# A change to a kernel

A Trainium2 kernel in raw Bass. Each change is traced through the code before it is run; then its result is given, and at the end why.

## The inputs

The reference program's inputs, by name, type and shape:

~~~text
x: float32 [2, 1024, 256]
ctx_1024: float32 [2, 77, 256]
mask_BxSxS2_ik1: int32 [2, 1024, 77]
L0_attn_Wq: float32 [256, 256]
L0_attn_Wk: float32 [256, 256]
L0_attn_Wv: float32 [256, 256]
L0_attn_rel_table: float32 [511, 16]
L0_attn_gamma: float32 [256]
L0_attn_beta: float32 [256]
L0_xattn_Wq: float32 [16, 256, 16]
L0_xattn_Wk: float32 [16, 256, 16]
L0_xattn_Wv: float32 [16, 256, 16]
L0_xattn_Wu: float32 [256, 256]
L0_xattn_bu: float32 [256]
L0_ffn_W1: float32 [8, 256, 1024]
L0_ffn_b1: float32 [8, 1024]
L0_ffn_W2: float32 [8, 1024, 256]
L0_ffn_b2: float32 [8, 256]
L0_ffn_gate_W: float32 [256, 8]
L0_ffn_shared_W: float32 [256, 256]
L0_ffn_shared_b: float32 [256]
L0_ffn_gamma: float32 [256]
L0_ffn_beta: float32 [256]
~~~

## The kernel

This version passes the check below. Parts that the changes do not touch are left out, as marked.

~~~python
from contextlib import ExitStack
import numpy as np
import concourse.bass as bass
from concourse import mybir
F32 = mybir.dt.float32
BF16 = mybir.dt.bfloat16
I32 = mybir.dt.int32
U32 = mybir.dt.uint32
ALU = mybir.AluOpType
ACT = mybir.ActivationFunctionType
AX = mybir.AxisListType
P = 128
B, S, D, H = 2, 1024, 256, 16
DH = D // H
NT = B * S // P
CP = S // P
KC = D // P
HG = 4
# ... lines 19 to 29 left out
EXPERTS, HID = 8, 1024
SLOT_TILES = 2 * NT + EXPERTS - 1
REGION_TILES = 2 * 1024 // P
ROW_TILES = EXPERTS * REGION_TILES + SLOT_TILES - 2 * NT
# ... lines 34 to 36 left out
ROUNDS = ((0, 2), (2, 5), (5, 8), (8, 11), (11, 14), (14, 16))
SURE = (2 * NT - 2) // 2
PAIRS = (SLOT_TILES - 3) // 2
CHUNK = 4
ARENA = 651 * 64
DX = D + 4
LATE_DMAS = 4 + 1 + 2 * B + 6 + 6
W2_AT, SGW_AT, X_AT, ACC_AT = (n * 256 for n in (256, 520, 529, 587))
def dims(ap, *free):
    return bass.AP(ap.tensor, ap.offset, [list(ap.ap[0])] + [list(f) for f in free])
def decoder_layer(nc, x, ctx_in, mask, wq, wk, wv, rel_rows, attn_g, attn_b, xwq, xwk, xwv, xwu, xbu,
                  w1, b1, w2, b2, gate_w, shared_w, shared_b, ffn_g, ffn_b, consts, out):
    scope = ExitStack()
    def sb(name, shape, dt=F32):
        return scope.enter_context(nc.sbuf_tensor(name, shape, dt))
    def sem(name):
        return scope.enter_context(nc.semaphore(name))
    with scope:
# ... lines 55 to 61 stand in the diff
        xh = xh_tag[:, :, 0:D]
        ident = sb("ident", [P, P])
        stats = sb("stats", [P, NT, 6])
        mv = sb("mv", [P, NT, 2])
        rstd = sb("rstd", [P, NT])
        shift = sb("shift", [P, NT])
        root_s, root_t = sb("root_s", [P, CP]), sb("root_t", [P, CP])
        rows_sb = sb("rows_sb", [P, 6, D])
        attn_g_sb, attn_b_sb, xbu_sb, shared_b_sb, ffn_g_sb, ffn_b_sb = (rows_sb[:, i, :] for i in range(6))
        slot = sb("slot", [P, 2, NT], U32)
        route_c = sb("route_c", [P, EXPERTS * (NT + 1 + EXPERTS + 1 + SLOT_TILES)])
        before = sb("before", [P, P], BF16)
        ones = sb("ones", [P, P], BF16)
        tile_expert = sb("tile_expert", [P, SLOT_TILES], I32)
        tile_row = sb("tile_row", [P, SLOT_TILES], I32)
        run = sb("run", [P, PAIRS - SURE], I32)[:, :]
# ... lines 78 to 94 left out
        tiles_of, base, ends = (sb(n, [P, EXPERTS])[:, :] for n in ("tiles_of", "base", "ends"))
# ... lines 96 to 102 left out
        ended = arena[:, SGW_AT // 4:SGW_AT // 4 + SLOT_TILES * EXPERTS].rearrange("p (j e) -> p j e", e=EXPERTS)
        last_f = arena[:, X_AT // 4 + 970:X_AT // 4 + 971]
        ended_x = arena[:, X_AT // 4:X_AT // 4 + SLOT_TILES * EXPERTS].rearrange("p (j e) -> p j e", e=EXPERTS)
        full = arena[:, X_AT // 4 + 512:X_AT // 4 + 512 + EXPERTS * NT].rearrange("p (e j) -> p e j", e=EXPERTS)
        ended_n, ended_w, rowf = (arena[:, X_AT // 4 + 768 + 64 * n:X_AT // 4 + 768 + 64 * n + SLOT_TILES] for n in range(3))
# ... lines 108 to 110 left out
            def take(self, shape, dt=F32):
                n = int(np.prod(shape[1:])) * mybir.dt.size(dt) // 4
                ap = arena[0:shape[0], self.at:self.at + n]
                self.at += n
                assert self.at <= ARENA, self.at
                ap = ap if dt == F32 else ap.bitcast(dt)
                names = "abcde"[:len(shape) - 1]
                sizes = dict(zip(names, shape[1:]))
                return ap.rearrange(f"p ({' '.join(names)}) -> p {' '.join(names)}", **sizes)
        r = Region(0)
        wq_sb, wk_sb, wv_sb = (r.take([P, KC, D]) for _ in range(3))
# ... lines 122 to 126 left out
        v_grp = [r.take([P, NKT, HG, 32]) for _ in range(B)]
# ... lines 128 to 142 left out
        q_stk[0], k_stk[0] = (r.take([P, HG, S], BF16)[0:STK] for _ in range(2))
# ... lines 144 to 150 left out
        xwq_sb, xwu_sb = (r.take([P, KC, D]) for _ in range(2))
# ... lines 152 to 156 left out
        xwk_sb, xwv_sb = (r.take([P, KC, D]) for _ in range(2))
# ... lines 158 to 160 left out
        zeros = zeros_tag[:, 0:D]
# ... lines 162 to 174 left out
        logits, hit, cand, lg2, pos = (r.take([P, CHUNK, EXPERTS]) for _ in range(5))
# ... lines 176 to 189 left out
        sgw_sb = Region(SGW_AT).take([P, KC, D + EXPERTS])
        r = Region(X_AT)
        xs_in = r.take([P, 2, DX])
        xs_t = r.take([P, 2, KC, P])
        y_sb = r.take([P, 2, D])
        b2_row = r.take([P, 2, D])
# ... lines 196 to 204 stand in the diff
        xh_flat = xh_tag[:, :, :].rearrange("p t f -> p (t f)")
        b1_row = xh_flat[:, 0:2 * HID].rearrange("p (a n) -> p a n", a=2)
        hid = xh_flat[:, 2 * HID:3 * HID]
        hid_t = xh_flat[:, 3 * HID:4 * HID].rearrange("p (k n) -> p k n", k=HID // P)
        ps = scope.enter_context(nc.psum_tensor("ps", [P, 8, 512], F32))
        x_in = [sem(f"x_in{b}") for b in range(B)]
# ... lines 211 to 230 left out
        late_in, sums_zero, zeros_set, xs_zero, ids_set = sem("late_in"), sem("sums_zero"), sem("zeros_set"), sem("xs_zero"), sem("ids_set")
        x_shifted = sem("x_shifted")
# ... lines 233 to 237 left out
        gate_read, seen_ready, slot_ready, count_ps, sh_added, sums_set = (sem(n) for n in (
            "gate_read", "seen_ready", "slot_ready", "count_ps", "sh_added", "sums_set"))
        o2_ps, o2t_ready, u_ps, x2_added = sem("o2_ps"), sem("o2t_ready"), sem("u_ps"), sem("x2_added")
        w1_in, w2_in, sgw_in = sem("w1_in"), sem("w2_in"), sem("sgw_in")
        x3_ps, x3_ready, sg_ps, sg_read, sg_act, halved = (sem(n) for n in (
            "x3_ps", "x3_ready", "sg_ps", "sg_read", "sg_act", "halved"))
        pair_ready, both_ready, rank_ps, rank_read = (sem(n) for n in ("pair_ready", "both_ready", "rank_ps", "rank_read"))
        route_done, scattered = sem("route_done"), sem("scattered")
        xs_landed = [sem(f"xs_landed{i}") for i in range(2)]
        b1_landed = [sem(f"b1_landed{i}") for i in range(2)]
# ... lines 248 to 255 stand in the diff
        out_ready, out_done = sem("out_ready"), sem("out_done")
        proj = ([(kind, m, n) for m in range(KC) for kind in "qk" for n in range(4)]
                + [("v", b, n) for b in range(B) for n in range(4)])
        qk_at = [c for c, (kind, _, _) in enumerate(proj) if kind != "v"]
        v_at = [c for c, (kind, _, _) in enumerate(proj) if kind == "v"]
        PB = 6
        block = scope.enter_context(nc.Block())
        def may_run(on, eng, i, body, counts):
            flag = on.alloc_register(f"run_{i}_{on.engine.name}")
            on.reg_load(flag, run[0:1, i - SURE:i - SURE + 1])
            with eng.If_ne(flag, 0):
                body(i)
            with eng.If_eq(flag, 0):
                for s, before_round, step in counts(i):
                    eng.wait_ge(s, before_round)
                    eng.sem_inc(s, step)
        def needed(on, eng, which):
            eng.wait_ge(flag_set, which + 1)
            flag = on.alloc_register(f"flag_{which}_{on.engine.name}")
# ... lines 275 to 277 left out
        def _(sp):
            for b in range(B):
                rows = x[b].rearrange("(a c o) f -> o a c f", c=CP, o=2)
                for o in range(2):
                    sp.dma_start(x_sb[64 * (1 - o):64 * (2 - o), CP * b:CP * (b + 1), :], rows[o]).then_inc(x_in[b], 16)
# ... lines 283 to 295 left out
            for b in range(B):
                rows = mask[b].rearrange("(a c o) t -> o a c t", c=CP, o=2)
                for o in range(2):
                    sp.dma_start(mask_sb[64 * (1 - o):64 * (2 - o), CP * b:CP * (b + 1), :], rows[o]).then_inc(late_in, 16)
            for i, row in enumerate((attn_g, attn_b, xbu, shared_b, ffn_g, ffn_b)):
# ... lines 301 to 305 left out
            for b in range(B):
                sp.dma_start(shift_dram[b].rearrange("c h (a s) -> (c h) a s", a=2),
                             zeros[0:3 * H, :].bitcast(BF16).unsqueeze(1).to_broadcast([3 * H, 2, 512])).then_inc(zero_out, 16)
            def load_block(g, b, landed, buf, blk):
                for stk, src, part in ((k_stk[buf], ks_dram, (0, 1, 2, 0, 1, 0)[blk]),
                                       (q_stk[buf], qs_dram, (0, 0, 0, 1, 1, 2)[blk])):
                    rows = src[b, part, bass.ds(64 * g, 64), :].rearrange("(h d) s -> d h s", h=HG)
                    sp.dma_start(stk[16 * blk:16 * blk + 16, :, :], rows).then_inc(landed, 16)
            def load_parts(g, b, landed, buf):
                for blk in range(6):
                    load_block(g, b, landed, buf, blk)
            for q, c in enumerate(qk_at):
# ... lines 318 to 321 left out
                first = len(qk_at) // 2 + 1
                if q == first:
                    for i in range(4):
                        sp.wait_ge(parts_out[i], 16 * (len(qk_at) // 8))
                if first <= q < first + 6:
                    load_block(0, 0, stk_in[0], 0, q - first)
# ... lines 328 to 347 left out
            def load_group(b, g, buf, parts_too=True):
                if parts_too:
                    load_parts(g, b, stk_in[buf], buf)
                sp.dma_start(q_stk[buf][96:99, :, :], shift_dram[b, :, bass.ds(HG * g, HG), :]).then_inc(stk_in[buf], 16)
            sp.wait_ge(zeros_set, 1)
            for g in range(NG):
# ... lines 354 to 356 left out
                if g == 0:
                    all_parts_out()
                if g >= 1:
                    for part in range(3 * g - 3, 3 * g):
                        n = ROW_TILES // 9
                        rows = xs_dram[n * P * part:n * P * (part + 1), :].rearrange("(t p) f -> p t f", p=P)
# ... lines 363 to 369 stand in the diff
                    sp.wait_ge(s_free, 2 * NKT * HG * i + (NKT * HG * (NG + o - 1) + 2))
                    load_group(1, g, o)
            def load_w1(e):
                sp.dma_start(w1_sb[:, e], w1[e].rearrange("(k p) n -> p k n", p=P)).then_inc(w1_in, 16)
            sp.wait_ge(att_done, B * NG)
            sp.dma_start(sgw_sb[:, :, 0:D], shared_w.rearrange("(k p) n -> p k n", p=P)).then_inc(sgw_in, 16)
# ... lines 376 to 398 left out
            def expert(j):
                return nc.sync.value_load(tile_expert[0:1, bass.ds(j, 1)], min_val=0, max_val=EXPERTS - 1)
            def slots_of(j):
                return bass.ds(nc.sync.value_load(tile_row[0:1, bass.ds(j, 1)], min_val=0, max_val=ROW_TILES - 1) * P, P)
            def load_rows(slots, buf):
                sp.dma_start(xs_in[:, buf, :], xs_dram[slots, :]).then_inc(xs_landed[buf], 16)
            def load_b1(e, buf):
                sp.dma_start(b1_row[:, buf, :], b1[bass.ds(e, 1), :].partition_broadcast(P)).then_inc(b1_landed[buf], 16)
            def load_b2(e, buf):
                sp.dma_start(b2_row[:, buf, :], b2[bass.ds(e, 1), :].partition_broadcast(P)).then_inc(b2_landed[buf], 16)
# ... lines 409 to 432 left out
            with sp.Fori(0, SURE) as i:
                round_sp(i)
            for i in range(SURE, PAIRS):
                may_run(nc.sync, sp, i, round_sp, lambda i: (
                    (xs_landed[0], 16 * (i + 2), 16), (xs_landed[1], 16 * (i + 1), 16),
                    (b1_landed[0], 16 * (i + 2), 16), (b1_landed[1], 16 * (i + 1), 16),
                    (b2_landed[0], 16 * (i + 1), 16), (b2_landed[1], 16 * (i + 1), 16)))
            final = nc.sync.value_load(last_tile[0:1, 0:1], min_val=2 * SURE + 2, max_val=SLOT_TILES - 1)
            e = expert(final)
            sp.wait_ge(y_ready, SLOT_TILES - 2)
            load_b2(e, 0)
            sums = sums_dram[0:NT * P, :].rearrange("(p t) f -> p t f", t=NT)
            sp.wait_ge(sums_set, 16 * (SLOT_TILES + 1))
            for n, (first, end) in enumerate(ROUNDS):
                sp.dma_start(y_in[:, first:end, :], sums[:, first:end, :]).then_inc(y_landed[n], 16)
            out_rows = out.rearrange("b (a c o) f -> b o a c f", c=CP, o=2)
            for n, (first, end) in enumerate(ROUNDS):
                sp.wait_ge(out_ready, n + 1)
                b = first // CP
                for o in range(2):
                    sp.dma_start(out_rows[b, o][:, first - CP * b:end - CP * b, :], x_sb[64 * (1 - o):64 * (2 - o), first:end, :])\
                        .then_inc(out_done, 16)
            sp.wait_ge(out_done, 16 * 2 * len(ROUNDS))
        @block.gpsimd
        def _(pool):
            nc.gpsimd.memset(zeros_tag, 0.0).then_inc(zeros_set, 1)
            pool.wait_ge(zeros_set, 1)
            nc.gpsimd.iota(zeros_tag[:, D:D + 1], [[0, 1]], base=NT * P, channel_multiplier=1,
                           allow_small_or_imprecise_dtypes=True).then_inc(ids_set, 1)
            nc.gpsimd.iota(xh_tag[:, :, D:D + 1], [[1, NT], [0, 1]], base=0, channel_multiplier=NT,
                           allow_small_or_imprecise_dtypes=True).then_inc(ids_set, 1)
# ... lines 464 to 474 left out
            nc.gpsimd.tensor_tensor(x_sb[:, :, :], x_sb[:, :, :], attn_b_sb.unsqueeze(1).to_broadcast([P, NT, D]),
                                    ALU.add).then_inc(x_shifted, 1)
# ... lines 477 to 498 left out
            def shift_batch(b, row):
                rows = x_sb[:, CP * b:CP * (b + 1), :]
                return nc.gpsimd.tensor_tensor(rows, rows, row.unsqueeze(1).to_broadcast([P, CP, D]), ALU.add)
            for b in range(B):
                pool.wait_ge(*((xh_ready, NT + CP), (second_ready, CP))[b])
                shift_batch(b, xbu_sb).then_inc(x_shifted, 1)
            pool.wait_ge(xs_zero, 16 * 9)
            for ch in range(NT // CHUNK):
                pool.wait_ge(slot_ready, ch + 1)
                for t in range(CHUNK * ch, CHUNK * (ch + 1)):
                    for k in range(2):
                        nc.gpsimd.indirect_dma_start(
                            out=xs_dram, out_offset=bass.IndirectOffsetOnAxis(ap=slot[:, k, t:t + 1], axis=0),
                            in_=xh_tag[:, t, :], in_offset=None).then_inc(scattered, 16)
                pool.wait_ge(sg_read, CHUNK * (ch + 1))
                rows = acc[:, CHUNK * ch:CHUNK * (ch + 1), :]
                nc.gpsimd.tensor_tensor(rows, rows, shared_b_sb.unsqueeze(1).to_broadcast([P, CHUNK, D]), ALU.add)\
                    .then_inc(sh_added, 1)
            pool.wait_ge(sg_act, NT // 4)
# ... lines 518 to 557 stand in the diff
            def sqrt_of_var(first, end):
                n_sqrt[0] += 1
                act.wait_ge(ln_var, n_sqrt[0])
                r = rstd[:, first:end]
                nc.scalar.activation(r, r, ACT.Sqrt).then_inc(ln_std, 1)
            def natural(b):
                act.wait_ge(xt_ready[b], CP // 2)
# ... lines 565 to 585 left out
            for c, (kind, m, n) in enumerate(proj):
# ... lines 587 to 630 left out
            for ch in range(NT // CHUNK):
# ... lines 632 to 635 left out
                for hg in range(NG):
                    for pr in range(2):
# ... lines 638 to 643 left out
                        if ch == 0 and (hg, pr) == (3, 0):
                            act.wait_ge(second_shift, 1)
                            for t in range(CP, NT):
                                nc.scalar.activation(xh[:, t, :], x_sb[:, t, :], ACT.Identity, scale=rstd[:, t:t + 1],
# ... lines 648 to 687 left out
            with act.Fori(0, SURE) as i:
                round_act(i)
            for i in range(SURE, PAIRS):
                may_run(nc.scalar, act, i, round_act, lambda i: ((xs_ready, 2 * i + 3, 2), (h_act, 2 * i + 2, 2)))
            activate(SLOT_TILES)
            for n, (first, end) in enumerate(ROUNDS):
                sqrt_of_var(first, end)
                act.wait_ge(out_moments, n + 1)
                for t in range(first, end):
                    last = nc.scalar.activation(y_in[:, t, :], y_in[:, t, :], ACT.Identity, scale=rstd[:, t:t + 1], bias=shift[:, t:t + 1])
                last.then_inc(out_normed, 1)
        @block.vector
        def _(dve):
            links = [0]
            def link(ins):
                links[0] += 1
                ins.then_inc(dve_link, 1)
                dve.wait_ge(dve_link, links[0])
            n_ln = [0]
            def inverse_root(r, v, eps, n, link):
                s, t = root_s[:, 0:n], root_t[:, 0:n]
                link(nc.vector.tensor_scalar(s, v, eps, None, ALU.add))
                link(nc.vector.tensor_scalar(t.bitcast(I32), s.bitcast(I32), 1, None, ALU.logical_shift_right))
                link(nc.vector.tensor_scalar(r.bitcast(I32), t.bitcast(I32), -1.0, float(0x5F3759DF), ALU.mult, ALU.add))
                for _ in range(NEWTON):
                    link(nc.vector.scalar_tensor_tensor(out=t, in0=r, scalar=-0.5, in1=s, op0=ALU.mult, op1=ALU.mult))
                    link(nc.vector.tensor_tensor(t, t, r, ALU.mult))
                    link(nc.vector.scalar_tensor_tensor(out=r, in0=t, scalar=1.5, in1=r, op0=ALU.add, op1=ALU.mult))
            def normalise(src, dst, b, eps):
# ... lines 717 to 723 left out
                nc.vector.tensor_scalar(r, mv[:, CP * b:CP * (b + 1), 1], eps, None, ALU.add).then_inc(ln_var, 1)
# ... lines 725 to 727 left out
                for t in range(CP * b, CP * (b + 1)):
                    last = nc.vector.tensor_scalar(dst[:, t, :], src[:, t, :], mv[:, t, 0:1], rstd[:, t:t + 1],
                                                   ALU.subtract, ALU.mult)
                    last.then_inc(xh_ready, 1)
            for b in range(B):
                dve.wait_ge(x_in[b], 32)
                normalise(x_sb, xh, b, 1e-5)
            dve.wait_ge(w_in, 16 * 13)
            nc.vector.tensor_copy(table[:, 0:T0 + 8], last_row[:, 0:1].to_broadcast([P, T0 + 8])).then_inc(table_fill, 1)
# ... lines 737 to 742 left out
            def first_rest(q):
                dve.wait_ge(part0, q + 1)
                nc.vector.tensor_tensor(rest[:, q % 4, :], ps[:, qk_at[q] % PB, :], parts[:, q % 4, 0, :],
                                        ALU.subtract).then_inc(rest1, 1)
            def third_part(q):
                dve.wait_ge(part1, q + 1)
                nc.vector.tensor_tensor(parts[:, q % 4, 2, :], rest[:, q % 4, :], parts[:, q % 4, 1, :],
                                        ALU.subtract).then_inc(part2, 1)
# ... lines 751 to 759 left out
            def bound(scale, which, linked):
                nc.vector.tensor_tensor(size_prod, size[:, :, 0], size[:, :, 1], ALU.mult).then_inc(bound_in, 1)
# ... lines 762 to 776 left out
            def negated_parts(rows, banks, into, linked, done):
                linked(nc.vector.tensor_scalar(rows, ps[0:H, 4:4 + banks, :].rearrange("p a n -> p (a n)"), -1.0, None, ALU.mult))
                linked(nc.vector.tensor_copy(into[:, 0, :], rows))
                linked(nc.vector.tensor_tensor(rows, rows, into[:, 0, :], ALU.subtract))
                linked(nc.vector.tensor_copy(into[:, 1, :], rows))
                nc.vector.tensor_tensor(into[:, 2, :], rows, into[:, 1, :], ALU.subtract).then_inc(done, 1)
            with needed(nc.vector, dve, 0):
                dve.sem_inc(max_read, 2)
                with dve.Fori(0, NG) as g:
                    for b in range(B):
                        for h in range(HG):
                            for t in range(CP):
                                u = CP * (HG * b + h) + t
                                dve.wait_ge(max_ps, B * HG * CP * g + (u + 1))
                                nc.vector.tensor_reduce(row_max[:, CP * b + t, bass.ds(HG * g + h, 1)],
# ... lines 792 to 800 left out
            def heads_of(b, g):
                return xh[:, CP * b:CP * (b + 1), bass.ds(64 * g, 64)].rearrange("p t (h d) -> p t h d", h=HG)
            turned = ps[:, 6:8, :].rearrange("p a (c h e) -> p (a c) h e", c=4, h=HG)
            def group_outputs(b, g):
# ... lines 805 to 812 left out
                nc.vector.tensor_tensor(o_n[:, :, :, :], turned[:, :, :, 0:DH],
                                        rden[:, :, :].unsqueeze(3).to_broadcast([P, CP, HG, DH]), ALU.mult).then_inc(dve_att, 1)
                dve.wait_ge(dve_att, 2 * n + 3)
                nc.vector.tensor_tensor(heads_of(b, g), heads_of(b, g), o_n[:, :, :, :], ALU.add).then_inc(att_done, 1)
# ... lines 817 to 819 left out
            nc.vector.tensor_reduce(ctx_t[:, :, :, CTX:CTX + 1], ctx_t[:, :, :, 0:CTX], AX.X, ALU.add).then_inc(ctx_ready, 1)
            dve.wait_ge(work_zero, 1)
            nc.vector.tensor_copy(v2_sb[:, :, :, DH], counts[:, 0:1].unsqueeze(2).to_broadcast([CTX + 1, B, H]))
            link(nc.vector.tensor_scalar(hide[:, :, 0:CTX], mask_sb, 0.0, NEG, ALU.is_equal, ALU.mult))
            link(nc.vector.tensor_reduce(hide_max[:, :], hide[:, :, 0:CTX], AX.X, ALU.max))
            nc.vector.tensor_scalar(hide[:, :, CTX], hide_max[:, :], -1.0, NEG, ALU.mult, ALU.add).then_inc(hide_ready, 1)
# ... lines 826 to 828 left out
            for m in range(KC):
                for j in range(H // KC):
                    last = nc.vector.tensor_scalar(k2_pad[:, :, H // KC * m + j, 0:CTX],
                                                   ps[:, 6, B * CTX * m:B * CTX * (m + 1)].rearrange("p (b t) -> p b t", b=B),
                                                   head_rows[:, j:j + 1], None, ALU.mult)
# ... lines 834 to 840 left out
            for g in range(NG):
# ... lines 842 to 845 left out
                nc.vector.tensor_copy(bias_t[:, P * nv:P * (nv + 1)], ps[:, 7, 0:1].to_broadcast([P, P])).then_inc(bias_out, 1)
                dve.wait_ge(bias_tr, g + 1)
                for b in range(B):
# ... lines 849 to 852 left out
                    last = nc.vector.tensor_copy(heads_of(b, g)[:, nv:CP], const.unsqueeze(1).to_broadcast([P, CP - nv, HG, DH]))
                last.then_inc(bias_read, 1)
                group_outputs(0, g)
            with dve.Fori(0, NG) as g:
# ... lines 857 to 861 left out
                def tile(t, j):
                    return t[:, bass.ds(2 * g + j, 1), :].squeeze(1)
# ... lines 864 to 874 left out
                dve.wait_ge(x_shifted, 1)
                moments(xh, 1e-3)
                for j in range(2):
                    last = nc.vector.scalar_tensor_tensor(out=tile(xh, j), in0=tile(xh, j), scalar=pair_mv[:, j, 0:1],
                                                          in1=attn_g_sb, op0=ALU.subtract, op1=ALU.mult)
                link_pair(last)
                for j in range(2):
                    last = nc.vector.scalar_tensor_tensor(out=tile(x_sb, j), in0=tile(xh, j), scalar=pair_r[:, j:j + 1],
                                                          in1=tile(x_sb, j), op0=ALU.mult, op1=ALU.add)
                link_pair(last)
                moments(x_sb, 1e-5)
                for j in range(2):
                    nc.vector.tensor_scalar(pair_rows[:, j, :], tile(x_sb, j), pair_mv[:, j, 0:1], pair_r[:, j:j + 1],
                                            ALU.subtract, ALU.mult).then_inc(xh_ready, 1)
# ... lines 889 to 893 left out
                nc.vector.tensor_reduce(sizes[:, :, 0, bass.ds(g, 1)], pair_q, AX.X, ALU.max, apply_absolute_value=True)
                nc.vector.tensor_copy(q2_t[0][:, :, bass.ds(256 * g, 256)], pair_q).then_inc(q2_ready, 1)
                group_outputs(1, g)
            def cross_bound(b, n):
# ... lines 898 to 900 left out
                with needed(nc.vector, dve, 1 + b):
                    linked = link_on(dve_max2[b])
                    for t in range(CP):
                        dve.wait_ge(max2_ps[b], t + 1)
                        ins = nc.vector.tensor_tensor(hidden_s.rearrange("p (g h) t -> p g h t", g=NG),
                                                      ps[:, 0:NG, 0:HG * CTX].rearrange("p g (h t) -> p g h t", h=HG),
                                                      hide[:, CP * b + t, 0:CTX].unsqueeze(1).unsqueeze(1).to_broadcast([P, NG, HG, CTX]),
                                                      ALU.add)
# ... lines 909 to 924 left out
            def second_scaled():
                for t in second:
                    last = nc.vector.scalar_tensor_tensor(out=xh[:, t, :], in0=xh[:, t, :], scalar=mv[:, t, 0:1],
                                                          in1=attn_g_sb, op0=ALU.subtract, op1=ALU.mult)
                link(last)
            def second_added():
                for t in second:
                    last = nc.vector.scalar_tensor_tensor(out=x_sb[:, t, :], in0=xh[:, t, :], scalar=rstd[:, t:t + 1],
                                                          in1=x_sb[:, t, :], op0=ALU.mult, op1=ALU.add)
                link(last)
            def second_normalised():
                nc.vector.scalar_tensor_tensor(out=shift[:, CP:NT], in0=mv[:, CP:NT, 0], scalar=-1.0, in1=rstd[:, CP:NT],
                                               op0=ALU.mult, op1=ALU.mult).then_inc(second_shift, 1)
# ... lines 938 to 945 left out
            def divide(n):
# ... lines 947 to 950 left out
                nc.vector.tensor_tensor(o2[:, :, 64 * hg:64 * (hg + 1)].rearrange("p t (h d) -> p t h d", h=HG),
                                        turned2[:, :, :, 0:DH],
                                        rden2.unsqueeze(3).to_broadcast([P, CHUNK, HG, DH]), ALU.mult).then_inc(o2_div, 1)
            def add_cross(ch):
                dve.wait_ge(x_shifted, 2 + ch // 2)
                for p in range(2):
                    dve.wait_ge(u_ps, 2 * ch + p + 1)
                    xs = x_sb[:, CHUNK * ch + 2 * p:CHUNK * ch + 2 * p + 2, :]
                    nc.vector.tensor_tensor(xs, ps[:, 6 + p, :].rearrange("p (t f) -> p t f", t=2), xs, ALU.add).then_inc(x2_added, 1)
            def moments3(ch):
                dve.wait_ge(x2_added, 2 * ch + 2)
                tiles = range(CHUNK * ch, CHUNK * (ch + 1))
                for t in tiles:
                    last = nc.vector.bn_stats(stats[:, t, :], x_sb[:, t, :])
                link(last)
                for t in tiles:
                    last = nc.vector.bn_aggr(mv[:, t, :], stats[:, t, :])
                link(last)
            def root3(ch):
                rows = slice(CHUNK * ch, CHUNK * (ch + 1))
                inverse_root(rstd[:, rows], mv[:, rows, 1], 1e-5, CHUNK, link)
            def normalise3(ch):
                for t in range(CHUNK * ch, CHUNK * (ch + 1)):
                    nc.vector.tensor_scalar(xh[:, t, :], x_sb[:, t, :], mv[:, t, 0:1], rstd[:, t:t + 1],
                                            ALU.subtract, ALU.mult).then_inc(xh_ready, 1)
# ... lines 976 to 978 left out
            thresholds, rev, tri, region, tiles_c = (route_c[:, a:b] for a, b in zip(at, at[1:] + [at[-1] + SLOT_TILES * EXPERTS]))
# ... lines 980 to 982 left out
            def first_largest(values, top, best, picked):
                link(nc.vector.tensor_reduce(top, values, AX.X, ALU.max))
                link(nc.vector.tensor_tensor(hit, values, top.unsqueeze(2).to_broadcast(e_names), ALU.is_equal))
                link(nc.vector.tensor_tensor(cand, hit, rev.unsqueeze(1).to_broadcast(e_names), ALU.mult))
                link(nc.vector.tensor_reduce(best, cand, AX.X, ALU.max))
                link(nc.vector.tensor_tensor(picked, cand, best.unsqueeze(2).to_broadcast(e_names), ALU.is_equal))
            def choose(ch):
# ... lines 990 to 992 left out
                link(nc.vector.scalar_tensor_tensor(out=lg2, in0=pick1, scalar=NEG, in1=logits, op0=ALU.mult, op1=ALU.add))
                first_largest(lg2, top2, best, pick2)
                nc.vector.tensor_tensor(over[:, CHUNK * ch:CHUNK * (ch + 1)], top2, top1, ALU.subtract)
                nc.vector.tensor_tensor(both, pick1, pick2, ALU.add).then_inc(both_ready, 1)
            def place(ch):
                dve.wait_ge(rank_ps, ch + 1)
                link(nc.vector.tensor_tensor(pos, ps[:, 7, 0:CHUNK * EXPERTS].rearrange("p (t e) -> p t e", e=EXPERTS),
                                             region.unsqueeze(1).to_broadcast(e_names), ALU.add))
                dve.sem_inc(rank_read, 1)
                rows = slice(CHUNK * ch, CHUNK * (ch + 1))
                for k in range(2):
                    link(nc.vector.tensor_tensor(hit, picks[:, k, rows, :], pos, ALU.mult))
                    link(nc.vector.tensor_reduce(place_f[:, k, rows], hit, AX.X, ALU.add))
                dve.wait_ge(pair_ready, ch + 1)
                link(nc.vector.tensor_scalar(over_one, over[:, rows], 1.0, None, ALU.add))
                link(nc.vector.reciprocal(weight, over_one))
                link(nc.vector.tensor_tensor(xh_tag[:, rows, D + 3], over[:, rows], weight, ALU.mult))
                link(nc.vector.tensor_tensor(xh_tag[:, rows, D + 2], weight, xh_tag[:, rows, D + 3], ALU.subtract))
                nc.vector.tensor_copy(slot[:, :, rows], place_f[:, :, rows]).then_inc(slot_ready, 1)
                if ch == NT // CHUNK - 1:
                    return
                link(nc.vector.tensor_reduce(both_n, both.rearrange("p t e -> p e t"), AX.X, ALU.add))
                link(nc.vector.tensor_tensor(seen[:, :], seen[:, :], both_n, ALU.add))
# ... lines 1016 to 1018 left out
            for ch in range(NT // CHUNK):
# ... lines 1020 to 1025 left out
                if ch == 0:
# ... lines 1027 to 1034 left out
                    second_moments(x_sb)
# ... lines 1036 to 1066 left out
            link(nc.vector.tensor_tensor(full, thresholds, ps[:, 6, 0:EXPERTS].unsqueeze(2).to_broadcast([P, EXPERTS, NT]), ALU.is_lt))
            link(nc.vector.tensor_reduce(tiles_of, full, AX.X, ALU.add))
            link(nc.vector.tensor_tensor(full[:, :, 0:EXPERTS], tri, tiles_of.unsqueeze(1).to_broadcast([P, EXPERTS, EXPERTS]),
                                         ALU.mult))
            link(nc.vector.tensor_reduce(base, full[:, :, 0:EXPERTS], AX.X, ALU.add))
            link(nc.vector.tensor_tensor(ends, base, tiles_of, ALU.add))
            by_tile = [P, SLOT_TILES, EXPERTS]
            link(nc.vector.tensor_tensor(ended, ends.unsqueeze(1).to_broadcast(by_tile), tiles_c, ALU.is_le))
            nc.vector.tensor_reduce(ended_n, ended, AX.X, ALU.add)
            link(nc.vector.tensor_tensor(ended_x, ended, tiles_of.unsqueeze(1).to_broadcast(by_tile), ALU.mult))
            link(nc.vector.tensor_reduce(ended_w, ended_x, AX.X, ALU.add))
            link(nc.vector.tensor_tensor(rowf, tiles_c[:, :, 0], ended_w, ALU.subtract))
            nc.vector.tensor_scalar(tile_expert[:, :], ended_n, EXPERTS - 1.0, None, ALU.min)
            link(nc.vector.tensor_scalar(expert_rank, ended_n, EXPERTS - 1.0, -1.0, ALU.min, ALU.mult))
            link(nc.vector.tensor_scalar(expert_rank, expert_rank, float(EXPERTS), None, ALU.add))
            for i in range(SURE, PAIRS):
                last = nc.vector.tensor_scalar(run_f[:, i - SURE:i - SURE + 1], ends[:, EXPERTS - 1:EXPERTS], 2.0 * i + 3, None, ALU.is_gt)
            link(last)
            nc.vector.tensor_copy(run, run_f)
            link(nc.vector.tensor_reduce(last_f, run_f, AX.X, ALU.add))
            nc.vector.tensor_scalar(last_tile, last_f, 2.0, 2.0 * SURE + 2, ALU.mult, ALU.add)
            nc.vector.scalar_tensor_tensor(out=tile_row[:, :], in0=ended_n, scalar=float(REGION_TILES), in1=rowf,
                                           op0=ALU.mult, op1=ALU.add).then_inc(route_done, 1)
            def sum_hidden(buf, n, nb):
                dve.wait_ge(h_ps, n)
                dve.wait_ge(b1_landed[buf], nb)
                nc.vector.tensor_tensor(hid, ps[:, 0:2, :].rearrange("p a n -> p (a n)"), b1_row[:, buf, :],
                                        ALU.add).then_inc(h_sum, 1)
# ... lines 1095 to 1105 stand in the diff
                dve.wait_ge(tag_half, n)
                nc.vector.tensor_tensor(row_weight[:, buf:buf + 1], row_weight[:, buf:buf + 1], xs_in[:, buf, D + 3:D + 4],
                                        ALU.add).then_inc(tag_ready, 1)
            def result(buf, n, landed, added=None):
                dve.wait_ge(y_ps, n)
                dve.wait_ge(b2_landed[buf], landed)
                dve.wait_ge(tag_ready, n)
                if added is not None:
                    dve.wait_ge(sums_set, added)
                nc.vector.tensor_tensor(y_sb[:, buf, :], ps[:, 6, 0:D], b2_row[:, buf, :], ALU.add).then_inc(y_sum, 1)
                dve.wait_ge(y_sum, n)
                nc.vector.tensor_scalar(y_sb[:, buf, :], y_sb[:, buf, :], row_weight[:, buf:buf + 1], None, ALU.mult).then_inc(y_ready, 1)
            sum_hidden(0, 1, 16)
            tags(0, 1, bass.ds(0, 1))
            turned_hidden(1)
# ... lines 1121 to 1153 stand in the diff
                rows = slice(first, end)
                for t in tiles:
                    last = nc.vector.bn_stats(stats[:, t, :], y_in[:, t, :])
                link(last)
                for t in tiles:
                    last = nc.vector.bn_aggr(mv[:, t, :], stats[:, t, :])
                link(last)
                r = rstd[:, first:end]
                nc.vector.tensor_scalar(r, mv[:, first:end, 1], 1e-5, None, ALU.add).then_inc(ln_var, 1)
                dve.wait_ge(ln_std, B + n + 1)
                link(nc.vector.reciprocal(r, r))
                nc.vector.scalar_tensor_tensor(out=shift[:, rows], in0=mv[:, rows, 0], scalar=-1.0, in1=r, op0=ALU.mult, op1=ALU.mult)\
# ... lines 1166 to 1168 left out
            finish(len(ROUNDS) - 1)
        @block.tensor
        def _(pe):
# ... lines 1172 to 1226 left out
            def turn_maxima(maxima, tiles, into):
                for t in range(tiles):
# ... lines 1229 to 1384 left out
            def scores2(ch, hg, pr):
# ... lines 1386 to 1389 left out
                at = slice(512 * i, 512 * (i + 1))
# ... lines 1391 to 1433 left out
            def turn_rows(first, bank_free, done):
                for p in range(2):
                    pe.wait_ge(*bank_free[p])
                    for k in range(KC):
                        for j in range(2):
                            last = nc.tensor.transpose(ps[:, 6 + p, 256 * k + P * j:256 * k + P * (j + 1)],
                                                       xh[:, first + 2 * p + j, P * k:P * (k + 1)], ident[:, :])
# ... lines 1441 to 1456 left out
            def ranks(ch):
# ... lines 1458 to 1467 left out
                nc.tensor.matmul(ps[:, 7, 0:n], ones[:, :], seen_bf[:, :].unsqueeze(1).to_broadcast([P, CHUNK, EXPERTS]),
# ... lines 1469 to 1548 left out
            def turn_tile(buf, n, ready=None):
# ... lines 1550 to 1552 left out
                for k in range(KC):
                    last = nc.tensor.transpose(ps[:, 7, P * k:P * (k + 1)], xs_in[:, buf, P * k:P * (k + 1)], ident[:, :])
                last.then_inc(xs_ps, 1)
            def layer1(j, buf, ready, summed=None):
                e = nc.tensor.value_load(tile_expert[0:1, bass.ds(j, 1)], min_val=0, max_val=EXPERTS - 1)
# ... lines 1558 to 1560 left out
                for half in range(2):
                    for k in range(KC):
                        last = nc.tensor.matmul(ps[:, half, :], xs_t[:, buf, k, :],
                                                w1_sb[:, bass.ds(e, 1), k, 512 * half:512 * (half + 1)].squeeze(1),
# ... lines 1565 to 1571 left out
            def layer2(j, n, taken=None):
                e = nc.tensor.value_load(tile_expert[0:1, bass.ds(j, 1)], min_val=0, max_val=EXPERTS - 1)
                pe.wait_ge(ht_ready, n)
                if taken is not None:
                    pe.wait_ge(y_ready, taken)
                for k in range(HID // P):
                    last = nc.tensor.matmul(ps[:, 6, 0:D], hid_t[:, k, :], w2_sb[:, bass.ds(e, 1), k, :].squeeze(1),
# ... lines 1579 to 1595 left out
            with pe.Fori(0, SURE) as i:
                round_pe(i)
            for i in range(SURE, PAIRS):
                may_run(nc.tensor, pe, i, round_pe, lambda i: (
                    (xs_ps, 2 * i + 3, 2), (h_ps, 2 * i + 2, 2), (ht_ps, 2 * i + 1, 2), (y_ps, 2 * i + 1, 2)))
            final = nc.tensor.value_load(last_tile[0:1, 0:1], min_val=2 * SURE + 2, max_val=SLOT_TILES - 1)
            turn_hidden(SLOT_TILES - 1)
            layer1(final, 0, SLOT_TILES, SLOT_TILES - 1)
            layer2(final - 1, SLOT_TILES - 1, SLOT_TILES - 2)
            turn_hidden(SLOT_TILES)
            layer2(final, SLOT_TILES, SLOT_TILES - 1)
# ... lines 1607 to 1610 left out
def constants():
# ... lines 1612 to 1615 left out
    pick = np.zeros((CTX + 1 + 3 * H, H, CTX + 1))
# ... lines 1617 to 1626 left out
    tiles = np.tile(np.arange(SLOT_TILES)[:, None], (1, EXPERTS))
    row = np.concatenate([thresholds.ravel(), EXPERTS - e, (e[None, :] < e[:, None]).ravel(), REGION_TILES * P * e, tiles.ravel()])
    c["route_c"] = np.tile(row.astype(np.float32), (P, 1))
    return c
def kernel(**inputs):
# ... lines 1632 to 1635 left out
    def give(name, a):
        a = np.ascontiguousarray(a)
        arrays[name] = a
        return nc.dram_tensor(name, a.shape, mybir.dt.from_np(a.dtype), kind="ExternalInput").ap()
# ... lines 1640 to 1647 left out
    out = nc.dram_tensor("out_0_dram", (B, S, D), F32, kind="ExternalOutput").ap()
# ... lines 1649 to 1651 left out
~~~

## The check

Each version is built for the chip and then run in the instruction-level simulator with its race detector on. The run must end, and the outputs must be finite and agree with the reference within bounds. A version can fail by a data race, a semaphore race, a deadlock, NaN or inf, wrong values, a read of memory that it has not written, or a refusal by the build. The simulator fills memory that was never written with NaN and refuses most reads of bytes that still belong to an earlier tile.

## Change 1, to the kernel above

~~~diff
--- before.py
+++ after.py
@@ -55,7 +55,7 @@
         qs_dram = nc.dram_tensor("q_parts", [B, 3, D, S], BF16).ap()
         ks_dram = nc.dram_tensor("k_parts", [B, 3, D, S], BF16).ap()
         xs_dram = nc.dram_tensor("rows_by_expert", [ROW_TILES * P, DX], F32).ap()
-        sums_dram = nc.dram_tensor("sums_by_row", [(NT + 1) * P, D], F32).ap()
+        sums_dram = nc.dram_tensor("sums_by_row", [(NT + 1 + 2 * (PAIRS - SURE)) * P, D], F32).ap()
         shift_dram = nc.dram_tensor("shift_parts", [B, 3, H, S], BF16).ap()
         x_sb = sb("x_sb", [P, NT, D])
         xh_tag = sb("xh_tag", [P, NT, DX])
@@ -196,9 +196,9 @@
         assert 4 * r.at <= X_AT + 9216
         r = Region(X_AT + 9216)
         expert_rank = r.take([P, SLOT_TILES])
-        row_f, row_weight = (r.take([P, 2]) for _ in range(2))
+        row_weight = r.take([P, 2])
         row_at = r.take([P, 2], U32)
-        spare_f, row_over = (r.take([P, 1]) for _ in range(2))
+        row_if_run = r.take([P, 2 * (PAIRS - SURE)], U32)
         run_f = r.take([P, PAIRS - SURE])
         y_in = Region(0).take([P, NT, D])
         assert 4 * r.at <= ACC_AT
@@ -248,8 +248,9 @@
         b2_landed = [sem(f"b2_landed{i}") for i in range(2)]
         xs_ps, xs_ready, h_ps, h_sum, h_act, ht_ps, ht_ready, y_ps, y_ready = (sem(n) for n in (
             "xs_ps", "xs_ready", "h_ps", "h_sum", "h_act", "ht_ps", "ht_ready", "y_ps", "y_ready"))
-        tag_half, tag_ready, row_at_set, y_sum, spare_set = (sem(n) for n in (
-            "tag_half", "tag_ready", "row_at_set", "y_sum", "spare_set"))
+        tag_half, tag_ready, y_sum, spare_set, row_copied = (sem(n) for n in (
+            "tag_half", "tag_ready", "y_sum", "spare_set", "row_copied"))
+        x_final = sem("x_final")
         y_landed = [sem(f"y_landed{i}") for i in range(len(ROUNDS))]
         second_shift, second_ready = sem("second_shift"), sem("second_ready")
         out_moments, out_normed = (sem(n) for n in ("out_moments", "out_normed"))
@@ -363,7 +364,9 @@
                         if part == 0:
                             sp.wait_ge(ids_set, 2)
                         sp.dma_start(rows, zeros_tag.unsqueeze(1).to_broadcast([P, n, DX])).then_inc(xs_zero, 16)
-            sp.dma_start(sums_dram[NT * P:, :], zeros).then_inc(sums_zero, 16)
+            n = 1 + 2 * (PAIRS - SURE)
+            sp.dma_start(sums_dram[NT * P:, :].rearrange("(t p) f -> p t f", p=P),
+                         zeros.unsqueeze(1).to_broadcast([P, n, D])).then_inc(sums_zero, 16)
             with sp.Fori(0, NG // 2) as i:
                 for o in range(2):
                     g = sp.snap(2 * i + o, min_val=0, max_val=NG - 1)
@@ -518,40 +521,29 @@
             nc.gpsimd.tensor_scalar(acc, acc, 0.5, None, ALU.mult).then_inc(halved, 1)
             pool.wait_ge(halved, 1)
             pool.dma_start(sums_dram[0:NT * P, :].rearrange("(p t) f -> p t f", t=NT), acc).then_inc(sums_set, 16)
-            nc.gpsimd.iota(spare_f, [[0, 1]], base=NT * P, channel_multiplier=1,
-                           allow_small_or_imprecise_dtypes=True).then_inc(spare_set, 1)
+            nc.gpsimd.iota(row_if_run, [[P, 2 * (PAIRS - SURE)]], base=(NT + 1) * P, channel_multiplier=1).then_inc(spare_set, 1)
             nc.gpsimd.tensor_tensor(x_sb[:, :, :], x_sb[:, :, :], ffn_b_sb.unsqueeze(1).to_broadcast([P, NT, D]),
                                     ALU.add).then_inc(x_shifted, 1)
             pool.wait_ge(sums_zero, 16)
-            pool.wait_ge(spare_set, 1)
-            def rows_of(buf, n):
-                pool.wait_ge(tag_ready, n)
-                nc.gpsimd.tensor_copy(row_at[:, buf:buf + 1], row_f[:, buf:buf + 1]).then_inc(row_at_set, 1)
-            def rows_if_run(buf, n, i):
-                pool.wait_ge(tag_ready, n)
-                nc.gpsimd.tensor_tensor(row_over, row_f[:, buf:buf + 1], spare_f, ALU.subtract).then_inc(spare_set, 1)
-                pool.wait_ge(spare_set, n - 2 * SURE)
-                nc.gpsimd.tensor_scalar(row_at[:, buf:buf + 1], row_over, run_f[:, i - SURE:i - SURE + 1], spare_f[:, 0:1],
-                                        ALU.mult, ALU.add).then_inc(row_at_set, 1)
-            def add_result(buf, n):
+            def add_result(buf, n, rows):
                 pool.wait_ge(y_ready, n)
-                pool.wait_ge(row_at_set, n)
+                nc.gpsimd.indirect_dma_start(
+                    out=sums_dram, out_offset=bass.IndirectOffsetOnAxis(ap=rows, axis=0),
+                    in_=y_sb[:, buf, :], in_offset=None, compute_op=ALU.add).then_inc(sums_set, 16)
+            for n in range(1, 2 * SURE + 2):
                 pool.wait_ge(sums_set, 16 * n)
-                nc.gpsimd.indirect_dma_start(
-                    out=sums_dram, out_offset=bass.IndirectOffsetOnAxis(ap=row_at[:, buf:buf + 1], axis=0),
-                    in_=y_sb[:, buf, :], in_offset=None, compute_op=ALU.add).then_inc(sums_set, 16)
-            rows_of(0, 1)
-            add_result(0, 1)
-            for n in range(2, 2 * SURE + 2):
-                rows_of((n - 1) % 2, n)
-                add_result((n - 1) % 2, n)
-            for i in range(SURE, PAIRS):
-                for o in range(2):
-                    rows_if_run(1 - o, 2 * i + (o + 2), i)
-                    add_result(1 - o, 2 * i + (o + 2))
+                add_result((n - 1) % 2, n, row_at[:, (n - 1) % 2:(n - 1) % 2 + 1])
+            for n in range(2 * SURE + 2, 2 * PAIRS + 2):
+                c = n - 2 * SURE - 2
+                add_result((n - 1) % 2, n, row_if_run[:, c:c + 1])
             for n in range(SLOT_TILES - 1, SLOT_TILES + 1):
-                rows_of((n - 1) % 2, n)
-                add_result((n - 1) % 2, n)
+                pool.wait_ge(sums_set, 16 * n)
+                add_result((n - 1) % 2, n, row_at[:, (n - 1) % 2:(n - 1) % 2 + 1])
+            pool.wait_ge(x_shifted, 2 + B)
+            for n, (first, end) in enumerate(ROUNDS):
+                rows = slice(first, end)
+                pool.wait_ge(x_final, n + 1)
+                nc.gpsimd.tensor_tensor(x_sb[:, rows, :], x_sb[:, rows, :], y_in[:, rows, :], ALU.add).then_inc(out_ready, 1)
         @block.scalar
         def _(act):
             n_sqrt = [0]
@@ -1095,11 +1087,11 @@
             def turned_hidden(n):
                 dve.wait_ge(ht_ps, n)
                 nc.vector.tensor_copy(hid_t, ps[:, 4:6, :].rearrange("p a (k n) -> p (a k) n", n=P)).then_inc(ht_ready, 1)
-            def tags(buf, n, tile, rows_read=None):
+            def tags(buf, n, tile, rows_read=None, taken=None):
                 if rows_read is not None:
-                    dve.wait_ge(row_at_set, rows_read)
+                    dve.wait_ge(sums_set, 16 * taken + 16)
                     dve.wait_ge(y_ready, rows_read)
-                nc.vector.tensor_copy(row_f[:, buf:buf + 1], xs_in[:, buf, D:D + 1])
+                nc.vector.tensor_copy(row_at[:, buf:buf + 1], xs_in[:, buf, D:D + 1])
                 nc.vector.scalar_tensor_tensor(out=row_weight[:, buf:buf + 1], in0=xs_in[:, buf, D + 1:D + 2],
                                                scalar=expert_rank[:, tile], in1=xs_in[:, buf, D + 2:D + 3],
                                                op0=ALU.is_equal, op1=ALU.mult).then_inc(tag_half, 1)
@@ -1121,33 +1113,42 @@
             sum_hidden(1, 2, 16)
             tags(1, 2, bass.ds(1, 1))
             result(0, 1, 16)
-            def round_dve(i, first=False):
+            def round_dve(i, first=False, may_be_skipped=False):
                 for o in range(2):
                     turned_hidden(2 * i + (o + 2))
                     sum_hidden(o, 2 * i + (o + 3), 16 * i + 32)
-                    tags(o, 2 * i + (o + 3), bass.ds(2 * i + (o + 2), 1), 2 * i + (o + 1))
+                    tags(o, 2 * i + (o + 3), bass.ds(2 * i + (o + 2), 1), 2 * i + (o + 1),
+                         min(2 * i + (o + 1), 2 * SURE + 1) if may_be_skipped else 2 * i + (o + 1))
+                    if may_be_skipped:
+                        n = 2 * i + (o + 2)
+                        dve.wait_ge(tag_ready, n)
+                        if n == 2 * SURE + 2:
+                            dve.wait_ge(spare_set, 1)
+                        nc.vector.tensor_copy(row_if_run[:, n - 2 * SURE - 2:n - 2 * SURE - 1], row_at[:, 1 - o:2 - o]).then_inc(row_copied, 1)
+                        dve.wait_ge(row_copied, n - 2 * SURE - 1)
+                        dve.wait_ge(sums_set, 16 * n)
                     result(1 - o, 2 * i + (o + 2), 16 * i + 16 * (o + 1), None if first and o == 0 else 32 * i + 16 * (o + 1))
             round_dve(0, True)
             with dve.Fori(1, SURE) as i:
                 round_dve(i)
             for i in range(SURE, PAIRS):
-                may_run(nc.vector, dve, i, round_dve, lambda i: (
+                may_run(nc.vector, dve, i, lambda i: round_dve(i, may_be_skipped=True), lambda i: (
+                    (row_copied, 2 * (i - SURE), 2),
                     (h_sum, 2 * i + 2, 2), (ht_ready, 2 * i + 1, 2), (y_ready, 2 * i + 1, 2),
                     (tag_half, 2 * i + 2, 2), (tag_ready, 2 * i + 2, 2), (y_sum, 2 * i + 1, 2)))
             final = nc.vector.value_load(last_tile[0:1, 0:1], min_val=2 * SURE + 2, max_val=SLOT_TILES - 1)
             turned_hidden(SLOT_TILES - 1)
             sum_hidden(0, SLOT_TILES, 16 * (PAIRS + 2))
-            tags(0, SLOT_TILES, bass.ds(final, 1), SLOT_TILES - 2)
+            tags(0, SLOT_TILES, bass.ds(final, 1), SLOT_TILES - 2, 2 * SURE + 1)
             result(1, SLOT_TILES - 1, 16 * (PAIRS + 1), 16 * (SLOT_TILES - 2))
             turned_hidden(SLOT_TILES)
             result(0, SLOT_TILES, 16 * (PAIRS + 2), 16 * (SLOT_TILES - 1))
-            dve.wait_ge(x_shifted, 2 + B)
             def finish(n):
                 rows = slice(*ROUNDS[n])
                 dve.wait_ge(out_normed, n + 1)
                 tiles = ROUNDS[n][1] - ROUNDS[n][0]
-                link(nc.vector.tensor_tensor(y_in[:, rows, :], y_in[:, rows, :], ffn_g_sb.unsqueeze(1).to_broadcast([P, tiles, D]), ALU.mult))
-                nc.vector.tensor_tensor(x_sb[:, rows, :], x_sb[:, rows, :], y_in[:, rows, :], ALU.add).then_inc(out_ready, 1)
+                nc.vector.tensor_tensor(y_in[:, rows, :], y_in[:, rows, :], ffn_g_sb.unsqueeze(1).to_broadcast([P, tiles, D]), ALU.mult)\
+                    .then_inc(x_final, 1)
             for n, (first, end) in enumerate(ROUNDS):
                 tiles = range(first, end)
                 dve.wait_ge(y_landed[n], 16)
~~~

### Trace

1. The hunks in order:
 - `sums_dram` grows by `2 * (PAIRS - SURE)` row tiles.
 - The arena tail loses `row_f`, `spare_f` and `row_over`, and gains `row_if_run`.
 - `row_at_set` goes; `row_copied` and `x_final` come.
 - The zero fill covers more tiles.
 - The gpsimd tail loses its row computation and the `sums_set` wait for the conditional tiles, and takes over the last add into `x_sb`.
 - `tags` writes `row_at` and waits on `sums_set`.
 - `round_dve` gains a copy into `row_if_run` and a wait on `sums_set`.
 - The skip list gains `row_copied`.
 - The final `tags` waits with `taken = 2 * SURE + 1`.
 - `finish` now only multiplies and increments `x_final`.

2. Constants. NT = 16, SLOT_TILES = 32 + 7 = 39, SURE = 15, PAIRS = 18. Results are numbered n = 1..39: 1..31 always run, 32..37 run in three conditional pairs, and 38 and 39 are final. `sums_dram` has 17 + 6 = 23 row tiles.

3. Space and shapes. `row_if_run` is [P, 6] U32. The tail from X_AT + 9216 = 144640 takes (39 + 2 + 2 + 6 + 3) * 4 = 208 bytes and ends at 144848, below ACC_AT = 150272. The zero fill writes n = 7 tiles, 17 * 128 rows in the first 16 tiles' complement: rows 2048..2943, exactly tiles 16..22. The iota gives 17 * 128 + 128c + p, at most 22 * 128 + 127 = 2943, which is in bounds. These sizes agree.

4. Operand legality. `row_at` is U32 written by a VectorE copy from an fp32 tag. The Trainium skill's VectorE page says integers are exact below 2^24, and the values stay below 2944. The U32 copy into `row_if_run` is exact for the same reason. The gpsimd add reads `x_sb` and `y_in`, both in SBUF.

5. Is the iota ordered before the DVE overwrites a column? The first possible copy has n = 32 and waits for `spare_set` 1. Later taken pairs can follow only a taken first pair, because the flag tests `ends > 2i + 3` and is monotone. In a skipped pair DVE writes nothing there, and the iota's reader is a gpsimd-issued DMA. The later `sums_zero` wait is no wait on the iota, yet many gpsimd operations and waits lie between. In particular, the DVE reaches final work long after. No separate failure is claimed here.

6. Sure tiles. Gpsimd does `pool.wait_ge(sums_set, 16 * n)` for n = 1..31, then waits for `y_ready` n. The initial copy gives 16, and result n brings `sums_set` to 16 * (n + 1). At n = 1 the wait is 16, at n = 16 it is 256, at n = 31 it is 496. One accumulating DMA is in flight at a time. DVE `tags` for n = 31 overwrites `row_at[:, 0]` after rows_read = 29, waiting for 16 * 29 + 16 = 480, so result 29 has landed. This part is sound.

7. Conditional tiles that run. For n = 32, `tags` for n = 33 waits for 512 while result 32 cannot yet be issued. Then `dve.wait_ge(sums_set, 16 * n)` waits for 512, before `y_ready` reaches 32. For n = 33 it waits for 528, for n = 37 for 592. Gpsimd has no wait of its own, but `y_ready` n carries the DVE wait. Again one DMA is in flight. `row_copied` reaches n - 31 and the copy is complete before `y_ready`.

8. Conditional tiles that are skipped. The list `(y_ready, 2 * i + 1, 2)` waits for the previous result and adds 2 at once. It contains no entry and no wait for `sums_set`. Gpsimd's loop
 `for n in range(2 * SURE + 2, 2 * PAIRS + 2)` calls `add_result` with only `pool.wait_ge(y_ready, n)`.
 Take only pair i = 17 skipped. `y_ready` is 35 when result 35 is ready, and the skip makes it 37. Gpsimd issues DMAs 35, 36 and 37 with nothing between them. All increment `sums_set`. Is this harmless because their rows differ? The destinations are: real or padding rows below tile 17 for 35, and tiles 21 and 22 for 36 and 37. The additions do not meet in DRAM. The semaphore remains to be checked.

9. Readers of `sums_set` after that. Gpsimd at n = 38 waits for 608 = 16 * 38, the sum of all increments so far; that is exact. DVE, however, runs `result(1, SLOT_TILES - 1, 16 * (PAIRS + 1), 16 * (SLOT_TILES - 2))`, which waits for 592 = 16 * 37 and then writes `y_sb[:, 1, :]`. That wait is meant to show that result 36, the last reader of buffer 1, has landed. With 35, 36 and 37 in flight, `sums_set` starts from 560 and can reach 592 with a mixture of their increments, while 36 still reads `y_sb[:, 1, :]`.

10. Could the queue order close this? The Trainium skill's DMA page says that two DMAs through the same engine are not ordered in completion, that nothing orders the 16 engines, and that two DMAs in flight on one semaphore can fill each other's count. Could another DVE wait cover it? `tags(0, SLOT_TILES, ..., SLOT_TILES - 2, 2 * SURE + 1)` waits for 512 and `y_ready` 37. `y_ps`, `b2_landed` and `tag_ready` say nothing about a gpsimd DMA. The wait stays open.

11. If all three pairs are skipped it is worse. DMAs 31..37 are in flight together from 496, and the 512 wait in the final `tags`, which guards `row_at[:, 0]` read by 31, can be met by 32's increments.

12. Does a skip happen? The last pair runs only if `ends > 37`, so 38 or 39 tiles in all. There are 4096 routed rows in 8 groups, each rounded up to 128, which gives about 36 tiles for ordinary data. The pair at i = 17 is then skipped. The data itself is not printed.

13. The output tail. `finish` increments `x_final` once per round, gpsimd waits for n + 1, adds, and raises `out_ready`; sync waits for n + 1. Gpsimd waits `x_shifted` 2 + B = 4 before touching `x_sb`. The chain is complete and free of a cycle.

14. Weighing. Sizes, row numbers and the tail hold. The skipped pairs leave several DMAs sharing `sums_set`, with a DVE wait at an intermediate value that different increments can meet. The consequence would be an overwrite of `y_sb[:, 1, :]` under a DMA, a data race behind the same wait. The wait is met first, so the forecast is a semaphore race, unless the routing fills 38 or more tiles.

Verdict before the run: it fails with a semaphore race (chance of passing: 14 in 100).

### Result

The version failed with a semaphore race.

~~~text
SemaphoreRace: DVE (I-4414) waits for semaphore $200 sums_set >= 592, which can be met by Pool (I-1426) (incremented it to 544), Pool (I-1430) (incremented it to 560), Pool (I-1434) (incremented it to 576), Pool (I-1438) (incremented it to 592) and also by Pool (I-1430) (incremented it to 560), Pool (I-1434) (incremented it to 576), Pool (I-1438) (incremented it to 592), Pool (I-1442) (incremented it to 608): on hardware the wait may pass after either.
~~~

## Trying a fix

Step 8 found the missing Pool wait and step 9 the DVE wait at 592. Results 33 to 37 raise `sums_set` from 528 to 608; any four reach 592, so only pair 15 ran. Step 11's 512 is mended too, and step 5's unwaited iota when all pairs skip.

~~~diff
--- before.py
+++ after.py
@@ -526,4 +526,5 @@
                                     ALU.add).then_inc(x_shifted, 1)
             pool.wait_ge(sums_zero, 16)
+            pool.wait_ge(spare_set, 1)
             def add_result(buf, n, rows):
                 pool.wait_ge(y_ready, n)
@@ -535,4 +536,5 @@
                 add_result((n - 1) % 2, n, row_at[:, (n - 1) % 2:(n - 1) % 2 + 1])
             for n in range(2 * SURE + 2, 2 * PAIRS + 2):
+                pool.wait_ge(sums_set, 16 * n)
                 c = n - 2 * SURE - 2
                 add_result((n - 1) % 2, n, row_if_run[:, c:c + 1])
~~~

Pool now issues result n only after `sums_set` reaches 16 * n, so one accumulating DMA is in flight. Result 37 follows a wait at 592 and cannot fill the DVE wait; results 32 and later likewise follow 512. Every count is reached by the DMA before it, so no cycle arises, and no space changes. Skipped additions no longer overlap, while the row scheme and the moved tail stay. A fault hidden in that tail is the remaining risk. Chance of passing: 86 in 100.

The patched version passed the check.

The run confirms that with both Pool waits the check passes; the patched version was not run on a chip. It cures the fault, with more order than needed: skipped results add into separate spare tiles, and that overlap is given up. A wait for 608 in the final `tags` and in `result(1, SLOT_TILES - 1, ...)` would be another place to mend. The `spare_set` wait was not tested alone, so its need is argued from the code.

## Why change 1 failed

The rule, from the Trainium skill's DMA page: DMAs in flight on one semaphore can fill each other's count. An increment that a wait did not count is safe when ordered after the wait or after the counted ones. Before the change `add_result` itself waited for `16 * n`, skipped or not.

An early pass is real on a chip. In the reported case the wait guards `y_sb[:, 1, :]`, which only skipped results 34 and 36 could still read. They add into tiles 19 and 21, never loaded into `y_in`, so by the code the outputs would survive (not run). With all pairs skipped, the 512 wait guards `row_at[:, 0]` for real result 31, and harm is possible (not run).

The trace in hindsight. Steps 8 and 9 decided it. Step 12 guessed "about 36 tiles" from unprinted data. With 36, `ends > 35` would run pair i = 16 and result 33 would have landed; the message has 33 in flight, so 34 or 35 tiles is likely. Its claim that i = 17 is skipped stands. Step 3 miscounts the zero fill as "17 * 128 rows": it is 7 * 128 = 896 rows, though its range 2048..2943 is right. Step 5 closed the iota question loosely, on "many gpsimd operations and waits". With all pairs skipped the failing version has no wait on the iota before the DMAs that read it; the patched version waits for `spare_set`, and neither result settles that case. Step 11's 512 race was not reported; in the patched version result 32 and later follow Pool's own wait for 512. Step 14 left open whether the `y_sb` overwrite matters: its late readers are skipped results, which reach spare rows only.

To carry over. When conditional work has a skip path that still issues DMAs, and a wait is moved into the part that is skipped, count how many can be in flight on one semaphore and check every later wait below their full total. Then trace whether the buffer that wait guards still has a reader whose result is used.
